# A change to a kernel

A Trainium2 kernel in raw Bass. Each change is traced through the code before it is run; then its result is given, and at the end why.

## The inputs

From the reference program:

~~~python
kernel_name = 'mk_macaron_d1_jaxref_r8_b66e17'
~~~

The reference program's inputs, by name, type and shape:

~~~text
L0_attn_x: float32 [4, 512, 128]
L0_attn_ln1_g: float32 [128]
L0_attn_ln1_b: float32 [128]
L0_attn_wq: float32 [128, 128]
L0_attn_wk: float32 [128, 128]
L0_attn_wv: float32 [128, 128]
L0_attn_wo: float32 [128, 128]
L0_attn_ln2_g: float32 [128]
L0_attn_ln2_b: float32 [128]
L0_attn_w1: float32 [128, 512]
L0_attn_w2: float32 [512, 128]
L0_ffn_router_W: float32 [128, 8]
L0_ffn_router_b: float32 [8]
L0_ffn_W1: float32 [8, 128, 512]
L0_ffn_b1: float32 [8, 512]
L0_ffn_W2: float32 [8, 512, 128]
L0_ffn_b2: float32 [8, 128]
~~~

## The kernel

This version passes the check below. Parts that the changes do not touch are left out, as marked.

~~~python
import numpy as np
import concourse.bass as bass
from concourse import mybir
from contextlib import ExitStack
P = 128
D = 128
B = 4
S = 512
TOK = B * S
T = TOK // P
GT = S // P
NG = T // GT
NE = 8
F = 512
FC = F // P
# ... lines 16 to 19 left out
NT = (TOK + NE * (P - 1)) // P
# ... lines 21 to 28 left out
MEAN_AT, RSTD_AT, TOK_AT, LG_AT = D, D + 1, D + 2, D + 4
# ... lines 30 to 38 left out
EPS = 1e-5
# ... lines 40 to 42 left out
def bc(ap, shape):
    return ap.broadcast_to(list(shape))
def macaron_kernel(nc, x_d, g1_d, b1_d, wq_d, wk_d, wv_d, wo_d, g2_d, b2_d, w1_d, w2_d,
# ... lines 46 to 50 left out
    xn_scr = nc.dram_tensor("xn_scratch", [TOK, D], f32, kind="Internal").ap()
    xn_scr_v = xn_scr.rearrange("(t p) d -> p t d", p=P)
    slot_scr = nc.dram_tensor("slot_scratch", [NT * P, D], f32, kind="Internal").ap()
    slot_scr_v = slot_scr.rearrange("(k p) d -> p k d", p=P)
    row_scr = nc.dram_tensor("row_scratch", [CODES * P, PW], f32, kind="Internal").ap()
# ... lines 56 to 59 left out
    with ctx:
        def sb(name, shape, dt=f32):
            return ctx.enter_context(nc.sbuf_tensor(name, shape, dt))
        def sem(name):
            return ctx.enter_context(nc.semaphore(name))
        x = sb("x", [P, T, D])
        xi = sb("xi", [P, T, D])
        xn = sb("xn", [P, T, D])
        stat = sb("stat", [P, GT, 6])
        mv = sb("mv", [P, T, 2])
# ... lines 70 to 75 stand in the diff
        wo = sb("wo", [D, D])
        w1 = sb("w1", [D, F])
        w2 = sb("w2", [P, FC, D])
        rw = sb("rw", [D, NE])
# ... lines 80 to 87 left out
        before = sb("before", [P, P], bf16)
# ... lines 89 to 94 left out
        mhalf = sb("mhalf", [P, GT, 2])
# ... lines 96 to 146 left out
        h1 = sb("h1", [P, 2, GT, D])
# ... lines 148 to 164 left out
        bank = [ctx.enter_context(nc.psum_tensor(f"bank{i}", [P, 512], f32)) for i in range(8)]
# ... lines 166 to 171 left out
        pool_chain = sem("pool_chain")
# ... lines 173 to 177 left out
        stats_ready = sem("stats_ready")
        rstd_ready = sem("rstd_ready")
# ... lines 180 to 210 left out
        hT_ready = sem("hT_ready")
        y_ps = sem("y_ps")
        y_ready = sem("y_ready")
# ... lines 214 to 221 stand in the diff
        k_ps = sem("k_ps")
        v_ps = sem("v_ps")
        q_out = sem("q_out")
# ... lines 225 to 260 left out
        ex1_ready = sem("ex1_ready")
        o_ready = sem("o_ready")
        out_done = [sem(f"out_done{u}") for u in range(UNROLL)]
# ... lines 264 to 270 stand in the diff
        class Tile:
            def __init__(self, k):
                self.k, self.parity, self.slot = k, k % 2, k % RING
# ... lines 274 to 295 left out
        def row_bank(b, j):
            return bank[(7, 6, 1, 3)[j]] if b + 1 == B else bank[6 + b % 2]
# ... lines 298 to 301 left out
        def _(sp):
# ... lines 303 to 324 left out
            for k in range(NT):
# ... lines 326 to 328 left out
                if k >= UNROLL:
                    sp.wait_ge(y_ready, 1 + k - UNROLL)
# ... lines 331 to 334 left out
            for k in range(NT - UNROLL, NT):
                sp.wait_ge(y_ready, 1 + k)
# ... lines 337 to 362 left out
        def _(pool):
            chain = [0]
            def link(ins):
                chain[0] += 1
                ins.then_inc(pool_chain, 1)
                pool.wait_ge(pool_chain, chain[0])
            g = nc.gpsimd
            g.memset(ident[:, :], 0.0).then_inc(pool_chain, 1)
            g.memset(ones_bf[:, :], 1.0).then_inc(pool_chain, 1)
            g.memset(bmask[:, :, :], 1.0).then_inc(pool_chain, 1)
            g.memset(hmask[:, :], 1.0).then_inc(pool_chain, 1)
            g.memset(before[:, :], 1.0).then_inc(pool_chain, 1)
            g.memset(avg[:, :], 1.0 / D).then_inc(pool_chain, 1)
            g.memset(sel_end[:, :, :], 1.0).then_inc(pool_chain, 1)
            g.memset(sel_gap[:, :, :], 1.0).then_inc(pool_chain, 1)
            g.memset(sel_step[:, :, :], 0.0).then_inc(pool_chain, 1)
            g.memset(add_step[:, 0:1], 0.0).then_inc(pool_chain, 1)
            g.memset(add_step[:, 1:2], float(TPE)).then_inc(pool_chain, 1)
            g.memset(ones_v[:, :], 1.0).then_inc(pool_chain, 1)
            g.memset(whole[:, :], (P - 1.0) / P - 0.498046875).then_inc(pool_chain, 1)
            chain[0] += 13
            g.memset(mhalf[:, :, :], -0.5).then_inc(const_ready, 1)
            pool.wait_ge(pool_chain, chain[0])
# ... lines 386 to 401 left out
            g.tensor_tensor(out=sel_end[:, :, :], in0=sel_end[:, :, :], in1=sel_gap[:, :, :], op=ALU.subtract
# ... lines 403 to 407 left out
            def normaliser(at):
                kind, n = LN[at]
                pool.wait_ge(stats_ready, at + 1)
                a, ts = at % 2, slice(n * GT, (n + 1) * GT)
                v = pay[:, ts, RSTD_AT:RSTD_AT + 1] if kind == "m1" else mv[:, ts, 1:2]
                g.tensor_scalar(vin[:, a, :, 0:1], v, 1.0, EPS, ALU.mult, ALU.add).then_inc(pool_chain, 1)
                chain[0] += 1
                if kind == "m1":
                    pool.wait_ge(pool_chain, chain[0])
                    g.tensor_tensor(out=v, in0=vin[:, a, :, 0:1], in1=mhalf[:, :, 0:1], op=ALU.pow).then_inc(rstd_ready, 1)
                    return
                if kind == "l" or kind == "m0" and n < BY_ACT:
                    g.tensor_scalar(nmean[:, a, :, :], mv[:, ts, 0:1], -1.0, None, ALU.mult).then_inc(pool_chain, 1)
                    chain[0] += 1
                    pool.wait_ge(pool_chain, chain[0])
                    link(g.tensor_tensor(out=rstd[:, ts, 0:1], in0=vin[:, a, :, 0:1], in1=mhalf[:, :, 0:1], op=ALU.pow))
# ... lines 424 to 441 stand in the diff
            for i in range(NG):
                at = where(last_e, ALU.not_equal, -(NE * (i + 1) - 1), [[0, 1]], 1, -float(TPE * (NE - 1)))
                if i + 1 < NG:
# ... lines 445 to 464 left out
            def move_rows():
# ... lines 466 to 472 left out
                link(g.tensor_scalar(eidf[:, :], code[:, :], 1.0 / TPE, 0.5 / TPE - 0.5, ALU.mult, ALU.add))
                link(g.tensor_scalar(eidf[:, :], eidf[:, :], MAGIC, MAGIC, ALU.add, ALU.subtract))
                g.tensor_scalar(eid[:, :], eidf[:, :], NE - 1.0, None, ALU.min).then_inc(eid_ready, 1)
                pool.wait_ge(xn_stored, 16 * NG)
                pool.wait_ge(src_ready, 1)
                for k in range(NT):
# ... lines 479 to 488 stand in the diff
                                         ).then_inc(yb_in[group], 16)
            def residuals(b):
                pool.wait_ge(h2_ready, b + 1)
                g.tensor_tensor(out=xi[:, b * GT:(b + 1) * GT, :], in0=xi[:, b * GT:(b + 1) * GT, :],
                                in1=x[:, b * GT:(b + 1) * GT, :], op=ALU.add).then_inc(res_ready, 1)
            def scatter_rows(b, part=range(GT)):
                pool.wait_ge(pos_ready, b + 1)
                for j in part:
# ... lines 497 to 499 left out
            def store_rows():
                for k in range(NT):
                    t = Tile(k)
                    pool.wait_ge(o_ready, k + 1)
                    g.indirect_dma_start(
                        out=out_rows, in_=ysb[:, k, :], in_offset=None, bounds_check=TOK - 1, oob_is_err=False,
# ... lines 506 to 520 stand in the diff
            for b in range(B):
                normaliser(LN_AT["l", b] - 1)
            for b in range(B - 1):
                residuals(b)
            normaliser(LN_AT["m1", 0] - 1)
            residuals(B - 1)
            pool.wait_ge(fill_done, 16 * len(range(0, FILL, T * D)))
            for b in range(1, B):
                scatter_rows(b - 1, range(GT // 2))
                normaliser(LN_AT["m1", b] - 1)
                scatter_rows(b - 1, range(GT // 2, GT))
            scatter_rows(B - 1)
            store_rows()
        @block.scalar
        def _(act):
            A = nc.scalar.activation
            def take_xn(m, g):
                act.wait_ge(xnT_ps, m * NG + g + 1)
                A(xnT[:, g * GT:(g + 1) * GT, :], bank[xn_bank(m, g)][:, :], ACT.Copy).then_inc(xnT_ready, 1)
            def take_last_xn():
                for n, bk in enumerate((0, 4)):
                    act.wait_ge(xnT_ps, 2 * NG + n)
                    A(xnT[:, T - GT + 2 * n:T - GT + 2 * n + 2, :], bank[bk][:, 2 * n * P:(2 * n + 2) * P], ACT.Copy
                      ).then_inc(xnT_ready, 1)
            def exponentials():
                act.wait_ge(lg_ready, picks(0))
                A(ex[:, :, :], lg[:, :, :], ACT.Exp).then_inc(ex_ready, 1)
            def chances(k):
                t = Tile(k)
                act.wait_ge(xp_in[t.ahead], 16 * (1 + t.round))
                A(ex1[:, t.ahead, :], Xp[:, t.ahead, LG_AT:PW], ACT.Exp).then_inc(ex1_ready, 1)
            def experts(m):
                for k in range(NT):
# ... lines 554 to 556 left out
                    for c in range(FC):
                        if k + 1 == NT and c % 2 == 0:
                            act.wait_ge(last_ps, m * FC // 2 + 1 + c // 2)
                        last = A(hT[:, t.slot, c * P:(c + 1) * P], up_bank(k, c)[:, c * P:(c + 1) * P],
                                 ACT.Relu, scale=0.5 if m else 1.0, bias=ewc[t.ahead][:, B1_AT + c:B1_AT + c + 1])
# ... lines 562 to 567 stand in the diff
                    last = A(xn[:, t, :], x[:, t, :], ACT.Identity, scale=rstd[:, t, 0:1], bias=shift[:, t, 0:1])
                last.then_inc(xn_by_act, 1)
# ... lines 570 to 575 stand in the diff
            take_xn(0, 2)
            take_xn(0, 3)
            renormalise(1)
            for g in range(BY_ACT):
# ... lines 580 to 584 left out
            act.wait_ge(w_in, 16 * 10)
            act.wait_ge(ones_ready, 1)
            def norm1(b):
                act.wait_ge(h1T_ps, b + 1)
# ... lines 589 to 600 stand in the diff
            def take_kv(b):
                s = b % 2
                act.wait_ge(k_ps, b + 1)
                A(ek[:, s, :, :], bank[3][:, :].rearrange("p (t d) -> p t d", d=D), ACT.Exp)
                A(rk[:, s, :, :], bank[3][:, :].rearrange("p (t d) -> p t d", d=D), ACT.Relu).then_inc(k_out, 1)
                act.wait_ge(v_ps, b + 1)
                A(vx[:, s, :, 0:D], bank[4][:, :].rearrange("p (t d) -> p t d", d=D), ACT.Copy).then_inc(v_out, 1)
            def take_q(b):
                s = b % 2
                act.wait_ge(q_ps, b + 1)
                A(eq[:, s, :], bank[2][:, :], ACT.Exp)
                A(rq[:, s, :], bank[2][:, :], ACT.Relu).then_inc(q_out, 1)
            def normal2(b):
                act.wait_ge(rstd_ready, LN_AT["l", b])
                for t in range(b * GT, (b + 1) * GT):
                    last = A(h1[:, b % 2, t % GT, :], xi[:, t, :], ACT.Identity, scale=rstd[:, t, 0:1], bias=shift[:, t, 0:1])
                last.then_inc(h2_ready, 1)
            def norm2(b):
                if b == 0:
                    act.wait_ge(gb_ready, 1)
                act.wait_ge(h2T_ps, b + 1)
                A(h1T[:, b % 2, :], bank[0][:, :], ACT.Identity, scale=gb[:, 2:3], bias=gb[:, 3:4]
                  ).then_inc(h2T_ready, 1)
            def lookup(b, chunks=range(FC)):
# ... lines 625 to 655 stand in the diff
            lookup(1, range(2))
            norm2(2)
            lookup(1, range(2, FC))
            norm2(3)
# ... lines 660 to 667 left out
            nc.scalar.preload_act_table(ACT.Exp)
# ... lines 669 to 679 left out
        def _(pe):
            mm = nc.tensor.matmul
            def keep_warm(n):
                for _ in range(n):
                    mm(bank[2][:, :], ones_bf[:, :], bc(ones_bf[:, :].unsqueeze(1), [P, 4, P]), start=True, stop=True)
            pe.wait_ge(const_ready, 2)
            keep_warm(WARM_START // 2)
            def turn_xn(m, g):
                if m == 0:
                    pe.wait_ge(x_in[g], 16)
                else:
                    pe.wait_ge(x3_ready, g + 1)
                    pe.wait_ge(h2T_ready, B)
# ... lines 693 to 724 left out
            def ranks():
# ... lines 726 to 730 left out
                def spread(t):
                    return bc(oh[:, t, :].unsqueeze(1), [P, T - 1 - t, NE])
# ... lines 733 to 743 left out
            def tile_list():
# ... lines 745 to 747 left out
                keep_warm(2)
                pe.wait_ge(inv_ready, 1)
                mm(bank[6][:, 0:NT], ones_v[0:NV - 1, :], inv[0:NV - 1, :], start=True, stop=True).then_inc(code_ps, 1)
            def ranks1(b):
                ts = slice(b * GT, (b + 1) * GT)
# ... lines 753 to 760 left out
                mm(R, before[:, :], oh[:, ts, :], start=False, stop=False, skip_group_check=True)
                if b >= 1:
                    pe.wait_ge(ohsum_ready, b)
                    mm(R, ones_bf[:, :], bc(ohsum[:, :].unsqueeze(1), [P, GT, NE]), start=False, stop=False,
                       skip_group_check=True)
                for j in range(GT - 1):
                    last = mm(R[:, (j + 1) * NE:GT * NE], ones_bf[:, :],
                              bc(oh[:, b * GT + j, :].unsqueeze(1), [P, GT - 1 - j, NE]),
                              start=False, stop=j == GT - 2, skip_group_check=True)
                last.then_inc(rank1_ps, 1)
            def tile_list1():
# ... lines 772 to 775 left out
                keep_warm(2)
# ... lines 777 to 781 left out
                keep_warm(2)
# ... lines 783 to 790 left out
            def experts(m, e):
# ... lines 792 to 809 left out
                def down(k):
                    t = Tile(k)
                    pe.wait_ge(hT_ready, m * NT + 1 + t.k)
                    if k + 1 == NT:
                        pe.wait_ge(o_ready if m else y_ready, t.k - 1)
# ... lines 815 to 819 left out
                if m == 1:
                    keep_warm(3)
# ... lines 822 to 836 left out
            for g in range(NG):
                keep_warm(2)
# ... lines 839 to 843 left out
            keep_warm(8)
            ranks()
            keep_warm(2)
            tile_list()
            keep_warm(WARM_ROUTE // 2)
            sources()
            keep_warm(WARM_GATHER // 2)
            pe.wait_ge(eid_ready, 1)
            e = load_list(pe, eid[0:1, 0:NT], NE - 1)
            keep_warm(2)
# ... lines 854 to 864 stand in the diff
            def keys_values(b):
                pe.wait_ge(h1T_ready, b + 1)
                if b >= 1:
                    pe.wait_ge(v_out, b)
                for bk, at, done in ((3, 0, k_ps), (4, D, v_ps)):
                    for j in range(GT):
                        last = mm(bank[bk][:, j * D:(j + 1) * D], h1T[:, b % 2, j * P:(j + 1) * P],
                                  wkv[:, at:at + D], start=True, stop=True)
# ... lines 873 to 884 left out
            def numerators(b):
                s = b % 2
                pe.wait_ge(KVm_ready, b + 1)
                pe.wait_ge(phiq_ready, b + 1)
                if b >= 1:
                    pe.wait_ge(x2_ready, b)
                for j in range(GT):
                    last = mm(bank[6 + j // 2][:, (j % 2) * (D + H):(j % 2 + 1) * (D + H)],
                              phiq[:, s, j * P:(j + 1) * P], KVm[:, s, :], start=True, stop=True)
                last.then_inc(num_ps, 1)
# ... lines 895 to 905 left out
            def turn2(b):
# ... lines 907 to 909 left out
                for j in range(GT):
                    last = nc.tensor.transpose(bank[0][:, j * P:(j + 1) * P], h1[:, b % 2, j, :], ident[:, :])
# ... lines 912 to 920 left out
            def down2(b):
                if b >= 2:
                    pe.wait_ge(x3_ready, 3 if b + 1 == B else b - 1)
                pe.wait_ge(act_ready, (b + 1) * FC)
                for j in range(GT):
                    if j == 1 and b >= 1:
                        logits(1, b - 1)
                    if j == GT - 1 and b >= 1:
                        ranks1(b - 1)
                        if b + 1 == B:
# ... lines 931 to 935 left out
                    if j + 1 == GT or b + 1 == B:
                        last.then_inc(w2_ps, 1)
            turn1(0)
            keys_values(0)
# ... lines 940 to 949 stand in the diff
                    turn2(0)
                    up2(0, range(3))
                turn_att(b)
                if more:
# ... lines 954 to 962 left out
            for b in range(1, B):
                if b + 1 < B:
# ... lines 965 to 969 left out
            keep_warm(1)
            turn_last(3)
            keep_warm(4)
            logits_last(1)
            keep_warm(5)
            ranks1(NG - 1)
            tile_list1()
            keep_warm(WARM_ROUTE // 2)
            pe.wait_ge(list_ready, 1)
            e = load_list(pe, lists[0:1, 0, :], NE - 1)
            keep_warm(12)
            experts(1, e)
        @block.vector
        def _(dve):
            chain = [0]
            v = nc.vector
            def link(ins):
                chain[0] += 1
                ins.then_inc(dve_chain, 1)
                dve.wait_ge(dve_chain, chain[0])
            def later(ins):
                chain[0] += 1
                ins.then_inc(dve_chain, 1)
                return chain[0]
            def statistics(kind, n, src, at=mv):
                for j in range(GT):
                    last = v.bn_stats(stat[:, j, :], src[:, n * GT + j, :])
                link(last)
                for j in range(GT):
                    last = v.bn_aggr(at[:, n * GT + j, :], stat[:, j, :])
                last.then_inc(stats_ready, 1)
                dve.wait_ge(stats_ready, LN_AT[kind, n])
            def normalise(dst, src, n):
                for j in range(GT):
                    t = n * GT + j
                    last = v.tensor_scalar(dst(j), src[:, t, :], mv[:, t, 0:1], rstd[:, t, 0:1],
                                           ALU.subtract, ALU.mult)
                return last
            def pick(m, g, n=1):
                ts, nt = slice(g * GT, (g + n) * GT), n * GT
                lg_at = pay[:, ts, LG_AT:PW] if m else lg[:, ts, :]
                scale = pay[:, ts, RSTD_AT:RSTD_AT + 1] if m else rstd[:, ts, 0:1]
                dve.wait_ge(logits_ps, m * NG + g + n)
                dve.wait_ge(rstd_ready, LN_AT[f"m{m}", g + n - 1])
                link(v.tensor_tensor(out=lg_at,
                                     in0=bank[logits_bank(m, g)][:, 0:nt * NE].rearrange("p (t e) -> p t e", e=NE),
                                     in1=bc(scale, [P, nt, NE]), op=ALU.mult))
                link(v.tensor_tensor(out=lg_at, in0=lg_at,
                                     in1=bc(rb[:, :].unsqueeze(1), [P, nt, NE]), op=ALU.add))
                link(v.tensor_reduce(lmax[:, ts], lg_at, AX, ALU.max))
                v.tensor_tensor(out=lg_at, in0=lg_at, in1=bc(lmax[:, ts].unsqueeze(2), [P, nt, NE]),
                                op=ALU.subtract).then_inc(lg_ready, 1)
# ... lines 1022 to 1024 left out
                link(v.scalar_tensor_tensor(out=key[:, ts, :], in0=lg_at, scalar=0.0,
                                            in1=bc(prefer[:, :].unsqueeze(1), [P, nt, NE]),
                                            op0=ALU.is_ge, op1=ALU.mult))
                link(v.tensor_reduce(kmax[:, ts], key[:, ts, :], AX, ALU.max))
                v.tensor_tensor(out=oh[:, ts, :], in0=key[:, ts, :], in1=bc(kmax[:, ts].unsqueeze(2), [P, nt, NE]),
                                op=ALU.is_equal).then_inc(oh_ready, 1)
            def gates():
                dve.wait_ge(ex_ready, 1)
                link(v.tensor_reduce(psum_e[:, :], ex[:, :, :], AX, ALU.add))
                link(v.reciprocal(gate[:, :], psum_e[:, :]))
                link(v.tensor_scalar(gate[:, :], gate[:, :], 0.5, None, ALU.mult))
            def row_hits(tiles):
                for t in tiles:
                    v.tensor_scalar(inr[:, t, :], rowid[:, :], rf[:, t:t + 1], token1[:, t:t + 1],
                                    ALU.is_equal, ALU.mult).then_inc(inr_ready, 1)
            def list_sources():
                dve.wait_ge(src_ps, 1)
                v.tensor_scalar(srcu[:, :], bank[4][:, 0:NT], 1.0, 0.0, ALU.subtract, ALU.max).then_inc(src_ready, 1)
            def route():
# ... lines 1044 to 1048 left out
                link(v.tensor_scalar(tcol[:, :], bank[5][0:NV, 0:1], 1.0 / P, (P - 1.0) / P - 0.498046875,
                                     ALU.mult, ALU.add))
                v.tensor_scalar(tcol[:, :], tcol[:, :], MAGIC, MAGIC, ALU.add, ALU.subtract).then_inc(tcol_ready, 1)
                dve.wait_ge(rank_ps, 1)
                R = bank[3]
                link(v.tensor_tensor(out=v3[:, :, :], in0=R[:, 0:T * NE].rearrange("p (t e) -> p t e", e=NE),
                                     in1=bc(ecap[:, :].unsqueeze(1), [P, T, NE]), op=ALU.add))
                v3_done = later(v.tensor_tensor(out=v3[:, :, :], in0=v3[:, :, :], in1=oh[:, :, :], op=ALU.mult))
                dve.wait_ge(dve_chain, v3_done)
                link(v.tensor_reduce(pos[:, :], v3[:, :, :], AX, ALU.add))
                link(v.tensor_scalar(qf[:, :], pos[:, :], 1.0 / P, -0.498046875, ALU.mult, ALU.add))
                dve.wait_ge(steps_ps, 1)
                steps_done = later(v.tensor_tensor(out=steps[:, :], in0=bank[5][0:NV, 2:4], in1=add_step[:, :], op=ALU.add))
                qf_done = later(v.tensor_scalar(qf[:, :], qf[:, :], MAGIC, MAGIC, ALU.add, ALU.subtract))
                dve.wait_ge(dve_chain, steps_done)
                v.tensor_scalar(inv[:, :], tileid[0:NV, :], steps[:, 0:1], steps[:, 1:2], ALU.is_ge, ALU.mult
                                ).then_inc(inv_ready, 1)
                dve.wait_ge(dve_chain, qf_done)
                link(v.scalar_tensor_tensor(out=rf[:, :], in0=qf[:, :], scalar=-float(P), in1=pos[:, :],
                                            op0=ALU.mult, op1=ALU.add))
                row_hits(range(2))
                dve.wait_ge(code_ps, 1)
                v.tensor_tensor(out=code[:, :], in0=bank[6][:, 0:NT], in1=tileid[:, :], op=ALU.add
                                ).then_inc(code_ready, 1)
                dve.wait_ge(code_ready, 1)
                v.tensor_tensor(out=inq[:, :, :], in0=bc(code[:, :].unsqueeze(1), [P, T, NT]),
                                in1=bc(qf[:, :].unsqueeze(2), [P, T, NT]), op=ALU.is_equal).then_inc(inq_ready, 1)
                row_hits(range(2, T))
                list_sources()
                link(v.tensor_tensor(out=kq[:, :, :], in0=inq[:, :, :], in1=bc(tileid[:, :].unsqueeze(1), [P, T, NT]),
                                     op=ALU.mult))
                link(v.tensor_reduce(ktok[:, :], kq[:, :, :], AX, ALU.add))
                v.scalar_tensor_tensor(out=posu[:, :], in0=ktok[:, :], scalar=float(P), in1=rf[:, :],
                                       op0=ALU.mult, op1=ALU.add).then_inc(posu_ready, 1)
                gates()
            def place(b):
                ts = slice(b * GT, (b + 1) * GT)
                R = bank[5][:, GT * NE:2 * GT * NE].rearrange("p (t e) -> p t e", e=NE)
                dve.wait_ge(rank1_ps, b + 1)
                link(v.tensor_tensor(out=v3[:, ts, :], in0=R, in1=oh[:, ts, :], op=ALU.mult))
                with nc.allow_low_precision(reason="a sum of one whole number below 2 to the 14 and zeros"):
                    v.tensor_reduce(posu1[:, ts], v3[:, ts, :], AX, ALU.add).then_inc(pos_ready, 1)
                if b + 1 < NG:
                    with nc.allow_low_precision(reason="sums of up to 16 ones"):
                        v.tensor_reduce(ohsum[:, :], oh[:, 0:(b + 1) * GT, :].rearrange("p t e -> p e t"), AX, ALU.add
# ... lines 1094 to 1097 left out
            def list_tiles():
                dve.wait_ge(counts_ps, 2)
                link(v.scalar_tensor_tensor(out=tcol1[:, :], in0=bank[4][0:NV1, 0:1], scalar=1.0 / P, in1=whole[:, :],
                                            op0=ALU.mult, op1=ALU.add))
                v.tensor_scalar(tcol1[:, :], tcol1[:, :], MAGIC, MAGIC, ALU.add, ALU.subtract).then_inc(tcol_ready, 1)
                dve.wait_ge(steps_ps, 2)
                link(v.tensor_tensor(out=steps1[:, :], in0=bank[4][0:NV1, 2:4], in1=add_step[0:NV1, :], op=ALU.add))
                v.tensor_scalar(inv1[:, :], tileid[0:NV1, :], steps1[:, 0:1], steps1[:, 1:2], ALU.is_ge, ALU.mult
                                ).then_inc(inv_ready, 1)
                dve.wait_ge(code_ps, 2)
                link(v.tensor_tensor(out=code[:, :], in0=bank[6][:, 0:NT], in1=tileid[:, :], op=ALU.add))
                v.tensor_scalar(lists[:, 1, :], code[:, :], CODES - 1.0, None, ALU.min).then_inc(codes_ready, 1)
                link(v.tensor_scalar(eidf[:, :], code[:, :], 1.0 / TPE, 0.5 / TPE - 0.5, ALU.mult, ALU.add))
                link(v.tensor_scalar(eidf[:, :], eidf[:, :], MAGIC, MAGIC, ALU.add, ALU.subtract))
                v.tensor_scalar(lists[:, 0, :], eidf[:, :], NE - 1.0, None, ALU.min).then_inc(list_ready, 1)
            def experts(m):
# ... lines 1114 to 1117 left out
                def take_y(k):
                    t = Tile(k)
                    dve.wait_ge(y_ps, m * NT + 1 + t.k)
                    if m == 0:
                        v.tensor_tensor(out=ysb[:, t.k, :], in0=bank[4 + t.parity][:, 0:D],
                                        in1=ewc[t.ahead][:, B2_AT:W2_AT], op=ALU.add).then_inc(y_ready, 1)
                    else:
                        dve.wait_ge(dve_chain, rest_done[k])
                        v.scalar_tensor_tensor(out=ysb[:, k, :], in0=bank[4 + t.parity][:, 0:D],
                                               scalar=gate1[:, k:k + 1], in1=ysb[:, k, :], op0=ALU.mult, op1=ALU.add
                                               ).then_inc(o_ready, 1)
                def normal(k):
# ... lines 1130 to 1133 left out
                    v.tensor_scalar(Xg[:, t.ahead, :], Xp[:, t.ahead, 0:D], Xp[:, t.ahead, MEAN_AT:MEAN_AT + 1],
                                    Xp[:, t.ahead, RSTD_AT:RSTD_AT + 1], ALU.subtract, ALU.mult).then_inc(xg_ready, 1)
                rest_done = {}
                def rest_of_rows(k):
                    t = Tile(k)
                    dve.wait_ge(ex1_ready, k + 1)
                    link(v.tensor_reduce(sum1[:, k:k + 1], ex1[:, t.ahead, :], AX, ALU.add))
                    link(v.reciprocal(gate1[:, k:k + 1], sum1[:, k:k + 1]))
                    rest_done[k] = later(v.scalar_tensor_tensor(
                        out=ysb[:, k, :], in0=ewc[t.ahead][:, B2_AT:W2_AT], scalar=gate1[:, k:k + 1],
                        in1=Xp[:, t.ahead, 0:D], op0=ALU.mult, op1=ALU.add))
# ... lines 1145 to 1153 left out
                for k in range(NT):
                    if m == 1 and k + 3 < NT:
                        normal(k + 3)
                    if k + 2 < NT:
                        take_x(k + 2)
# ... lines 1159 to 1164 stand in the diff
                g = tiles[0] // GT
                if tiles[0] % GT == 0:
                    dve.wait_ge(yb_in[g], 16 * GT)
                for t in tiles:
                    x_done = v.scalar_tensor_tensor(out=x[:, t, :], in0=Yg[:, t, :], scalar=gate[:, t:t + 1],
                                                    in1=x[:, t, :], op0=ALU.mult, op1=ALU.add)
                link(x_done)
                for t in tiles:
# ... lines 1173 to 1187 stand in the diff
            def renormalise(g):
                dve.wait_ge(rstd_ready, LN_AT["m0", g])
                normalise(lambda j: xn[:, g * GT + j, :], x, g).then_inc(xn_ready, 1)
            dve.wait_ge(const_ready, 2)
            for i in range(NG):
                last = v.tensor_reduce(sums[:, i, :], ident[:, 0:(NG - i) * GT * NE].rearrange("p (t e) -> p e t", e=NE),
                                       AX, ALU.add)
# ... lines 1195 to 1198 left out
            v.tensor_tensor(out=rwc[:, :], in0=rw[:, :], in1=bank[4][:, 0:NE], op=ALU.subtract).then_inc(rwc_ready, 1)
# ... lines 1200 to 1203 left out
            pick(0, 2, 2)
            renormalise(3)
            dve.wait_ge(eb1_T, 1)
            v.tensor_copy(ew[:, :, B1_AT:B2_AT], bank[7][:, 0:NE * FC].rearrange("p (e c) -> p e c", c=FC)
# ... lines 1208 to 1219 stand in the diff
                s = b % 2
                dve.wait_ge(k_out, b + 1)
                phi(phik[:, s, :, :], ek[:, s, :, :], rk[:, s, :, :], phik_ready)
            def phi_q(b):
                s = b % 2
                dve.wait_ge(q_out, b + 1)
                phi(phiq[:, s, :], eq[:, s, :], rq[:, s, :], phiq_ready)
            def mask_kv(b):
                s = b % 2
                if b == 0:
                    dve.wait_ge(const_ready, 13)
                dve.wait_ge(kvsum_ps, b + 1)
                v.tensor_tensor(out=KVm[:, s, 0:D], in0=bank[5][:, 0:D], in1=bmask[:, :, :].rearrange("p h e -> p (h e)"),
                                op=ALU.mult)
                v.tensor_scalar(KVm[:, s, D:D + H], hmask[:, :], bank[5][:, D:D + 1], None, ALU.mult
                                ).then_inc(KVm_ready, 1)
            def divide(b):
                s = b % 2
                dve.wait_ge(num_ps, b + 1)
                nd = [bank[6 + j][:, 0:2 * (D + H)].rearrange("p (t n) -> p t n", t=2) for j in range(2)]
                for j in range(2):
                    last = v.tensor_scalar(den[:, s, 2 * j:2 * j + 2, :], nd[j][:, :, D:D + H], 1e-6, None, ALU.add)
                link(last)
                link(v.reciprocal(rden[:, s, :, :], den[:, s, :, :]))
                for j in range(2):
                    ts = slice(2 * j, 2 * j + 2)
                    last = v.tensor_tensor(
                        out=att[:, s, ts, :].rearrange("p t (h e) -> p t h e", e=DH),
                        in0=nd[j][:, :, 0:D].rearrange("p t (h e) -> p t h e", e=DH),
                        in1=bc(rden[:, s, ts, :].unsqueeze(3), [P, 2, H, DH]), op=ALU.mult)
                last.then_inc(att_ready, 1)
            def residual(b):
                dve.wait_ge(wo_ps, b + 1)
                dve.wait_ge(xi_ready, b + 1)
                xb = xi[:, b * GT:(b + 1) * GT, :]
                v.tensor_tensor(out=xb, in0=bank[6][:, :].rearrange("p (t d) -> p t d", d=D), in1=xb, op=ALU.add
                                ).then_inc(x2_ready, 1)
            def begin2(b):
                dve.wait_ge(x2_ready, b + 1)
                statistics("l", b, xi)
            def quantise(b, chunks=range(FC)):
                for c in chunks:
                    n = b * FC + c
                    dve.wait_ge(u_ps, n + 1)
                    if b >= 1:
# ... lines 1265 to 1294 stand in the diff
                if b >= 1:
                    pick(1, b - 1)
                    place(b - 1)
                dve.wait_ge(w2_ps, b + 1)
                dve.wait_ge(res_ready, b + 1)
                v.tensor_tensor(out=pay[:, b * GT:(b + 1) * GT, 0:D],
                                in0=bank[6 + b % 2][:, :].rearrange("p (t d) -> p t d", d=D),
                                in1=xi[:, b * GT:(b + 1) * GT, :], op=ALU.add).then_inc(x3_ready, 1)
                dve.wait_ge(x3_ready, b + 1)
                statistics("m1", b, pay[:, :, 0:D], pay[:, :, MEAN_AT:RSTD_AT + 1])
            def last_rows(j):
                t = T - GT + j
                dve.wait_ge(w2_ps, B + j)
                v.tensor_tensor(out=pay[:, t, 0:D], in0=row_bank(B - 1, j)[:, j * P:(j + 1) * P], in1=xi[:, t, :], op=ALU.add
                                ).then_inc(x3_ready, 1)
                dve.wait_ge(x3_ready, B + j)
                return later(v.bn_stats(stat[:, j, :], pay[:, t, 0:D]))
            dve.wait_ge(res_ready, B)
# ... lines 1313 to 1318 left out
            for j in range(GT):
                last = v.bn_aggr(pay[:, T - GT + j, MEAN_AT:RSTD_AT + 1], stat[:, j, :])
            last.then_inc(stats_ready, 1)
            dve.wait_ge(stats_ready, LN_AT["m1", B - 1])
# ... lines 1323 to 1330 left out
_OUTS = [((B, S, D), 'float32')]
def kernel(**inputs):
# ... lines 1333 to 1338 left out
    for name in _INS:
        a = _np.ascontiguousarray(inputs[name])
        arrays[f"in_{name}_dram"] = a
        args.append(nc.dram_tensor(f"in_{name}_dram", a.shape, _mybir.dt.from_np(a.dtype), kind="ExternalInput").ap())
    for i, (shape, dtype) in enumerate(_OUTS):
        dt = _mybir.dt.from_np(_np.dtype(dtype))
        args.append(nc.dram_tensor(f"out_{i}_dram", shape, dt, kind="ExternalOutput").ap())
# ... lines 1346 to 1349 left out
~~~

## The check

Each version is built for the chip and then run in the instruction-level simulator with its race detector on. The run must end, and the outputs must be finite and agree with the reference within bounds. A version can fail by a data race, a semaphore race, a deadlock, NaN or inf, wrong values, a read of memory that it has not written, or a refusal by the build. The simulator fills memory that was never written with NaN and refuses most reads of bytes that still belong to an earlier tile.

## Change 1, to the kernel above

~~~diff
--- before.py
+++ after.py
@@ -70,6 +70,10 @@
         vin = sb("vin", [P, 2, GT, 2])
         rstd = sb("rstd", [P, T, 2])
         nmean = sb("nmean", [P, 2, GT, 1])
+        avar = sb("avar", [P, T, 2])
+        alog = sb("alog", [P, T, 2])
+        aguess = sb("aguess", [P, T, 2])
+        astep = sb("astep", [P, GT, 2])
         shift = sb("shift", [P, T, 2])
         wq = sb("wq", [D, D])
         wkv = sb("wkv", [D, 2 * D])
@@ -214,8 +218,11 @@
         y_stored = [sem(f"y_stored{g}") for g in range(NG)]
         w2_in = sem("w2_in")
         yb_in = [sem(f"yb_in{g}") for g in range(NG)]
+        a_var = sem("a_var")
+        a_log = sem("a_log")
+        a_guess = sem("a_guess")
+        a_ready = sem("a_ready")
         h1_ready = sem("h1_ready")
-        h1_half_ready = sem("h1_half_ready")
         h1T_ps = sem("h1T_ps")
         h1T_ready = sem("h1T_ready")
         q_ps = sem("q_ps")
@@ -264,7 +271,7 @@
         PICKS = [[(0, 2), (2, 2)], [(g, 1) for g in range(NG)]]
         def picks(m, g=NG - 1):
             return m * len(PICKS[0]) + 1 + [first + n > g for first, n in PICKS[m]].index(True)
-        LN = [(kind, b) for kind in ("m0", "a", "l", "m1") for b in range(B)]
+        LN = [(kind, b) for kind in ("m0", "l", "m1") for b in range(B)]
         LN_AT = {k: i + 1 for i, k in enumerate(LN)}
         def uses(ahead):
             return len(range(ahead, NT, UNROLL))
@@ -424,18 +431,9 @@
                     g.tensor_tensor(out=shift[:, ts, 0:1], in0=rstd[:, ts, 0:1], in1=nmean[:, a, :, :],
                                     op=ALU.mult).then_inc(rstd_ready, 1)
                     return
-                if kind != "a":
-                    pool.wait_ge(pool_chain, chain[0])
-                    g.tensor_tensor(out=rstd[:, ts, 0:1], in0=vin[:, a, :, 0:1], in1=mhalf[:, :, 0:1], op=ALU.pow
-                                    ).then_inc(rstd_ready, 1)
-                    return
-                g.tensor_scalar(vin[:, a, :, 1:2], v, 1.0 + EPS, EPS * EPS, ALU.mult, ALU.add).then_inc(pool_chain, 1)
-                g.tensor_scalar(nmean[:, a, :, :], mv[:, ts, 0:1], -1.0, None, ALU.mult).then_inc(pool_chain, 1)
-                chain[0] += 2
                 pool.wait_ge(pool_chain, chain[0])
-                link(g.tensor_tensor(out=rstd[:, ts, :], in0=vin[:, a, :, :], in1=mhalf[:, :, :], op=ALU.pow))
-                g.tensor_tensor(out=shift[:, ts, :], in0=rstd[:, ts, :], in1=bc(nmean[:, a, :, :], [P, GT, 2]),
-                                op=ALU.mult).then_inc(rstd_ready, 1)
+                g.tensor_tensor(out=rstd[:, ts, 0:1], in0=vin[:, a, :, 0:1], in1=mhalf[:, :, 0:1], op=ALU.pow
+                                ).then_inc(rstd_ready, 1)
             pool.wait_ge(const_ready, 2)
             for at in range(NG):
                 normaliser(at)
@@ -479,10 +477,10 @@
                     gather(k)
                 g.memset(xn[:, :, :], 1.0).then_inc(fill_ready, 1)
                 pool.wait_ge(posu_ready, 1)
-            def bring_back(group, part=range(GT)):
+            def bring_back(group):
                 pool.wait_ge(y_stored[group], 16 * tiles_of(group))
                 here = slot_scr[0:UPTO[group] * P, :]
-                for j in part:
+                for j in range(GT):
                     t = group * GT + j
                     g.indirect_dma_start(out=Yg[:, t, :], out_offset=None, in_=here,
                                          in_offset=bass.IndirectOffsetOnAxis(ap=posu[:, t:t + 1], axis=0)
@@ -506,15 +504,8 @@
                         out_offset=bass.IndirectOffsetOnAxis(ap=Xp[:, t.ahead, TOK_AT:TOK_AT + 1].bitcast(u32), axis=0)
                         ).then_inc(out_done[t.ahead], 16)
             move_rows()
-            bring_back(0)
-            bring_back(1)
-            normaliser(LN_AT["a", 0] - 1)
-            bring_back(2)
-            normaliser(LN_AT["a", 1] - 1)
-            bring_back(3, range(GT // 2))
-            normaliser(LN_AT["a", 2] - 1)
-            bring_back(3, range(GT // 2, GT))
-            normaliser(LN_AT["a", 3] - 1)
+            for b in range(B):
+                bring_back(b)
             pool.wait_ge(w_in, 16 * 10)
             g.tensor_scalar(gb[:, 2:4], gb[:, 2:4], 10.0, None, ALU.mult).then_inc(gb_ready, 1)
             g.tensor_scalar(ew[:, :, B1_AT:W2_AT], ew[:, :, B1_AT:W2_AT], 0.5, None, ALU.mult).then_inc(b2_halved, 1)
@@ -562,6 +553,14 @@
                     last.then_inc(hT_ready, 1)
                     if m == 1:
                         chances(k)
+                    elif k == 20:
+                        guess_rstd(0)
+            def guess_rstd(b):
+                ts = slice(b * GT, (b + 1) * GT)
+                act.wait_ge(a_var, 2 * (b + 1))
+                A(alog[:, ts, :], avar[:, ts, :], ACT.Ln).then_inc(a_log, 1)
+                act.wait_ge(a_log, b + 1)
+                A(aguess[:, ts, :], alog[:, ts, :], ACT.Exp, scale=-0.5).then_inc(a_guess, 1)
             def renormalise(g):
                 act.wait_ge(rstd_ready, LN_AT["m0", g])
                 for t in range(g * GT, (g + 1) * GT):
@@ -570,6 +569,7 @@
             def store_xn(g):
                 wait_xn(act, g)
                 act.dma_start(xn_scr_v[:, g * GT:(g + 1) * GT, :], xn[:, g * GT:(g + 1) * GT, :]).then_inc(xn_stored, 16)
+            nc.scalar.preload_act_table_set("natural_log_exp_and_others")
             take_xn(0, 0)
             take_xn(0, 1)
             renormalise(0)
@@ -589,12 +589,12 @@
                 A(h1T[:, b % 2, :], bank[0][:, :], ACT.Identity, scale=gb[:, 0:1], bias=gb[:, 1:2]
                   ).then_inc(h1T_ready, 1)
             def normal1(b):
-                act.wait_ge(rstd_ready, LN_AT["a", b])
-                for t in range(b * GT, (b + 1) * GT if b else GT // 2):
+                act.wait_ge(a_ready, b + 1)
+                for t in range(b * GT, (b + 1) * GT):
                     last = A(h1[:, b % 2, t % GT, :], x[:, t, :], ACT.Identity, scale=rstd[:, t, 1:2], bias=shift[:, t, 1:2])
                 last.then_inc(h1_ready, 1)
             def attention_input(b):
-                act.wait_ge(rstd_ready, LN_AT["a", b])
+                act.wait_ge(a_ready, b + 1)
                 for t in range(b * GT, (b + 1) * GT):
                     last = A(xi[:, t, :], x[:, t, :], ACT.Identity, scale=rstd[:, t, 0:1], bias=shift[:, t, 0:1])
                 last.then_inc(xi_ready, 1)
@@ -625,31 +625,40 @@
                 for c in chunks:
                     act.wait_ge(level_ready, b * FC + c + 1)
                     A(actT[:, b % 2, c, :], level[:, c, :], ACT.Gelu_apprx_tanh, scale=0.1).then_inc(act_ready, 1)
-            normal1(0)
-            norm1(0)
-            take_kv(0)
-            normal1(1)
-            take_q(0)
-            for b in range(B):
-                if b + 1 < B:
-                    norm1(b + 1)
-                if b == 0:
-                    attention_input(0)
-                if b + 1 < B:
-                    if b + 2 < B:
-                        normal1(b + 2)
-                    take_kv(b + 1)
-                else:
-                    norm2(0)
-                    normal2(1)
-                    normal2(2)
+            def take_att(b):
                 act.wait_ge(attT_ps, b + 1)
                 A(attT[:, b % 2, :], bank[1][:, :], ACT.Copy).then_inc(attT_ready, 1)
-                if b + 1 < B:
-                    take_q(b + 1)
-                    attention_input(b + 1)
-                if b + 2 == B:
-                    normal2(0)
+            normal1(0)
+            guess_rstd(1)
+            norm1(0)
+            normal1(1)
+            take_kv(0)
+            take_q(0)
+            norm1(1)
+            attention_input(0)
+            take_kv(1)
+            take_att(0)
+            guess_rstd(2)
+            take_q(1)
+            normal1(2)
+            attention_input(1)
+            norm1(2)
+            take_kv(2)
+            take_att(1)
+            take_q(2)
+            guess_rstd(3)
+            normal1(3)
+            attention_input(2)
+            norm1(3)
+            take_kv(3)
+            take_att(2)
+            take_q(3)
+            attention_input(3)
+            normal2(0)
+            norm2(0)
+            normal2(1)
+            normal2(2)
+            take_att(3)
             norm2(1)
             lookup(0)
             normal2(3)
@@ -854,11 +863,9 @@
             pe.wait_ge(w2_in, 16 * NE)
             experts(0, e)
             pe.wait_ge(w_in, 16 * 10)
-            keep_warm(6)
+            keep_warm(2)
             def turn1(b):
                 pe.wait_ge(h1_ready, b + 1)
-                if b == 0:
-                    pe.wait_ge(h1_half_ready, 1)
                 for j in range(GT):
                     last = nc.tensor.transpose(bank[0][:, j * P:(j + 1) * P], h1[:, b % 2, j, :], ident[:, :])
                 last.then_inc(h1T_ps, 1)
@@ -940,10 +947,12 @@
             queries(0)
             for b in range(B):
                 more = b + 1 < B
+                if b == 0:
+                    turn1(1)
                 sum_kv(b)
-                if more:
+                numerators(b)
+                if b >= 1 and more:
                     turn1(b + 1)
-                numerators(b)
                 if more:
                     keys_values(b + 1)
                 else:
@@ -1159,6 +1168,8 @@
                     if m == 1:
                         rest_of_rows(k)
                     take_y(k)
+                    if m == 0 and k == 20:
+                        finish_rstd(0)
                     if m == 0 and k in BACK:
                         take_back(BACK[k])
             def take_back(tiles):
@@ -1173,15 +1184,35 @@
                     stat_done = v.bn_stats(stat[:, t % GT, :], x[:, t, :])
                 if (tiles[-1] + 1) % GT == 0:
                     link(stat_done)
-                    for t in range(g * GT, (g + 1) * GT):
-                        mv_done = v.bn_aggr(mv[:, t, :], stat[:, t % GT, :])
-                    mv_done.then_inc(stats_ready, 1)
+                    first_variances(g)
+            def first_variances(b):
+                ts = slice(b * GT, (b + 1) * GT)
+                for j in range(GT):
+                    last = v.bn_aggr(mv[:, b * GT + j, :], stat[:, j, :])
+                link(last)
+                v.tensor_scalar(avar[:, ts, 0:1], mv[:, ts, 1:2], 1.0, EPS, ALU.mult, ALU.add).then_inc(a_var, 1)
+                v.tensor_scalar(avar[:, ts, 1:2], mv[:, ts, 1:2], 1.0 + EPS, EPS * EPS, ALU.mult, ALU.add).then_inc(a_var, 1)
+            def first_statistics(b):
+                for j in range(GT):
+                    last = v.bn_stats(stat[:, j, :], x[:, b * GT + j, :])
+                link(last)
+                first_variances(b)
+            def finish_rstd(b):
+                ts = slice(b * GT, (b + 1) * GT)
+                dve.wait_ge(a_guess, b + 1)
+                link(v.scalar_tensor_tensor(out=astep[:, :, :], in0=aguess[:, ts, :], scalar=-0.5, in1=aguess[:, ts, :],
+                                            op0=ALU.mult, op1=ALU.mult))
+                link(v.tensor_tensor(out=astep[:, :, :], in0=astep[:, :, :], in1=avar[:, ts, :], op=ALU.mult))
+                link(v.scalar_tensor_tensor(out=rstd[:, ts, :], in0=astep[:, :, :], scalar=1.5, in1=aguess[:, ts, :],
+                                            op0=ALU.add, op1=ALU.mult))
+                v.scalar_tensor_tensor(out=shift[:, ts, :], in0=rstd[:, ts, :], scalar=-1.0,
+                                       in1=bc(mv[:, ts, 0:1], [P, GT, 2]), op0=ALU.mult, op1=ALU.mult).then_inc(a_ready, 1)
             def combine(g):
                 dve.wait_ge(yb_in[g], 16 * GT)
                 for t in range(g * GT, (g + 1) * GT):
                     last = v.scalar_tensor_tensor(out=x[:, t, :], in0=Yg[:, t, :], scalar=gate[:, t:t + 1],
                                                   in1=x[:, t, :], op0=ALU.mult, op1=ALU.add)
-                return last
+                link(last)
             def begin0(g):
                 dve.wait_ge(x_in[g], 16)
                 statistics("m0", g, x)
@@ -1208,12 +1239,6 @@
                           ).then_inc(ebias_ready, 1)
             route()
             experts(0)
-            def begin(b):
-                if b < 2:
-                    dve.wait_ge(stats_ready, LN_AT["a", b])
-                    return
-                link(combine(b))
-                statistics("a", b, x)
             def phi(dst, e, r, done):
                 v.scalar_tensor_tensor(out=dst, in0=e, scalar=1.0, in1=r, op0=ALU.min, op1=ALU.add).then_inc(done, 1)
             def phi_k(b):
@@ -1265,30 +1290,38 @@
                         dve.wait_ge(act_ready, n - FC + 1)
                     v.tensor_scalar(level[:, c, :], hidden_bank(c)[:, :], -float(HALF), HALF - 1.0, ALU.max, ALU.min
                                     ).then_inc(level_ready, 1)
-            begin(0)
-            dve.wait_ge(rstd_ready, LN_AT["a", 0])
-            for t in range(GT // 2, GT):
-                last = v.tensor_scalar(h1[:, 0, t, :], x[:, t, :], mv[:, t, 0:1], rstd[:, t, 1:2], ALU.subtract, ALU.mult)
-            last.then_inc(h1_half_ready, 1)
-            begin(1)
+            finish_rstd(1)
             phi_k(0)
-            begin(2)
             phi_q(0)
-            for b in range(B):
-                mask_kv(b)
-                if b >= 1:
-                    begin2(b - 1)
-                divide(b)
-                if b + 1 < B:
-                    phi_k(b + 1)
-                if b == 0:
-                    begin(3)
-                if b + 1 == B:
-                    quantise(0, range(3))
-                residual(b)
-                if b + 1 < B:
-                    phi_q(b + 1)
-            begin2(B - 1)
+            mask_kv(0)
+            combine(2)
+            divide(0)
+            first_statistics(2)
+            phi_k(1)
+            finish_rstd(2)
+            residual(0)
+            phi_q(1)
+            mask_kv(1)
+            combine(3)
+            divide(1)
+            first_statistics(3)
+            phi_k(2)
+            residual(1)
+            phi_q(2)
+            finish_rstd(3)
+            mask_kv(2)
+            begin2(0)
+            divide(2)
+            phi_k(3)
+            begin2(1)
+            residual(2)
+            phi_q(3)
+            mask_kv(3)
+            begin2(2)
+            divide(3)
+            quantise(0, range(3))
+            residual(3)
+            begin2(3)
             quantise(0, range(3, FC))
             for b in range(B - 1):
                 quantise(b + 1)
~~~

### Trace

1. Hunks in order.
- New SBUF: `avar`, `alog`, `aguess` are [P,16,2] (128 bytes per partition each) and `astep` is [P,4,2] (32 bytes).
- New semaphores `a_var`, `a_log`, `a_guess`, `a_ready`; `h1_half_ready` is gone.
- `LN` loses kind "a", so it has 12 entries: m0 1–4, l 5–8, m1 9–12.
- Pool `normaliser` drops the "a" branch; `bring_back` loses `part`; its five calls become four consecutive ones.
- ACT gains `guess_rstd`, called at k == 20 in `experts`, and a table preload; `normal1` and `attention_input` wait on `a_ready`; the attention sequence is unrolled.
- PE drops the half wait and warm-up matmuls, puts `turn1(1)` before `sum_kv(0)` and later `turn1(b+1)` after `numerators(b)`.
- DVE gains `first_variances`, `first_statistics`, `finish_rstd`; `combine` links itself; the attention sequence is unrolled.

2. Does the renumbering hold? Previously `stats_ready` got one increment per LN entry. `take_back` no longer increments it and `statistics("a")` is gone, so increments are m0 ×4, l ×4, m1 ×4. `begin2(0)` waits 5 through `LN_AT["l", 0]`, and Pool's `normaliser(4)` waits `at + 1` = 5. `rstd_ready` follows likewise: four, then 5 for `normal2(0)`. In `normaliser`, an m0 group past `BY_ACT` still reaches `pool.wait_ge(pool_chain, chain[0])` and the pow. The counts agree.

3. Is the arithmetic right? Variance v gives `avar` = v+e and v(1+e)+e², the same two radicands the removed Pool code used. `Ln` then `Exp` with scale -0.5 gives g near a^-1/2. `astep` = -0.5g², times a, then (astep+1.5)·g: one Newton step. `shift` = -rstd·mean, with the mean broadcast to [P,4,2]. This matches the old product with `nmean`. The old DVE half of h1 computed (x-mean)·rstd, equal to ACT's scale and bias form.

4. Are DVE's dependent operations fenced? The Trainium skill's Vector page says the pipeline drain does not make a same-engine read-after-write safe. In `first_variances`, `link(last)` stands between `bn_aggr` and the `avar` reads of `mv`; in `finish_rstd` each of three results is linked before its reader. `take_back` and `first_statistics` link the last `bn_stats`, whose queue is strict FIFO. `combine` ends with `link(last)`, and `divide` stands before `first_statistics`. On ACT, `a_log` is waited before `Exp` reads `alog`.

5. Can `a_var` or `a_guess` be met by the wrong increment? DVE alone increments `a_var`, two per group in order 0,1,2,3; ACT waits 2,4,6,8 in that order. `a_guess` and `a_ready` have one producer and one increment per group. No ambiguity appears.

6. The k == 20 calls: NT = (2048+1016)//128 = 23, so k = 20 exists. ACT waits `a_var` 2 after its tile-20 `hT_ready`; DVE waits `a_guess` 1 after `take_y(20)`, before `take_back(BACK[20])`. Group 0 must thus finish in `BACK` at k ≤ 19. The table is among the left-out lines. If that holds, DVE's earlier tiles need only hT up to 20, already issued by ACT, and Pool's `bring_back(0)` waits only stores of done tiles. The old `begin(b < 2)` shows groups 0 and 1 finish inside `experts`; group 0's exact key remains unseen. For group 1, `guess_rstd(1)` follows `normal1(0)` and `finish_rstd(1)` follows `experts(0)`, so it closes.

7. First attention trip. ACT: `normal1(0)`, guess 1, `norm1(0)` on h1T_ps 1, `normal1(1)` on a_ready 2. PE: `turn1(0)`, kv 0, q 0, `turn1(1)` on h1_ready 2. DVE `finish_rstd(1)` precedes `phi_k(0)`, so a_ready 2 comes without PE. ACT then takes kv 0 and q 0; DVE makes phik, phiq, `mask_kv(0)` on kvsum 1; PE numerators 0; `divide(0)`. `phi_k(1)` needs ACT `take_kv(1)`, whose `norm1(1)` is fed by `turn1(1)`. ACT `take_att(0)` needs `divide(0)`, which is earlier on DVE. `guess_rstd(2)` needs a_var 6 from `first_statistics(2)`, before `finish_rstd(2)`. No cycle in the printed waits.

8. Middle trip, b=1. `numerators(1)` waits x2_ready 1, given by `residual(0)`, before `mask_kv(1)`. Then `turn1(2)` waits h1_ready 3: `normal1(2)` after `take_q(1)` and a_ready 3. `phi_k(2)` waits k_out 3, past `norm1(2)`. `guess_rstd(3)` wants a_var 8, from `first_statistics(3)`, before `finish_rstd(3)`. `turn1(3)` follows the same pattern on a_ready 4.

9. Last trip. PE at b=3: `numerators(3)` needs x2_ready 3 from `residual(2)`, then `turn2(0)` needs `normal2(0)`, on rstd 5 from `begin2(0)`. ACT `normal2(2)` waits rstd 7 before `take_att(3)`: `begin2(2)` stands before `divide(3)`, so no loop. `up2(0)` gets h2T_ready from `norm2(0)`, ahead of `take_att(3)`. `quantise(0, range(3))` then `residual(3)` follow.

10. Reuse of buffers. h1[0]: `normal1(2)` overwrites what `turn1(0)` read, closed by h1T_ps 1 in `norm1(0)`; `normal2(2)` comes after `norm2(0)` waited h2T_ps 1. h1T: `norm1(2)` follows `take_kv(0)` and `take_q(0)`; `norm1(3)` follows `take_kv(1)` and `take_q(1)`. Bank 0: `turn1(2)` follows `keys_values(1)`, which waited h1T_ready 2; `turn1(3)` follows `keys_values(2)` with 3. Bank 5: `sum_kv(1)` follows `numerators(0)`, which waited KVm_ready 1. Reordered accesses stay fenced.

11. `rstd` has three writers. DVE's write of group b follows ACT's renormalise reads through `a_guess`, a later completion on ACT's FIFO. Pool's l write of column 0 follows `attention_input(b)` through xi_ready, `residual`, x2_ready, `begin2`, stats_ready. Column 1 is read only by `normal1`, and no later writer is printed.

12. Removed Pool waits: scaling `ew` by 0.5 used to follow the "a" normalisers. Now it follows all four `bring_back` waits on `y_stored`, which should mean all tiles have been computed and stored; `tiles_of` is not printed. `x` reads in `residuals` remain behind h2_ready.

13. Legality: every new DVE operand is SBUF fp32; Ln and Exp share `natural_log_exp_and_others` per the ScalarE page. Whether `preload_act_table_set` is a builder method is not shown. SBUF grows 416 bytes; semaphores grow by three.

14. No fault is established. The riskiest new access is DVE's write of `rstd` in `finish_rstd`, closed by `dve.wait_ge(a_guess, b + 1)`. Remaining risk is an early k == 20 wait against the unseen `BACK`, then the preload name. The forecast is a pass.

Verdict before the run: it passes the check (chance of passing: 80 in 100).

### Result

The version failed with a data race.

~~~text
PsumBankConflict: PSUM bank conflict (core 0): PE WRITE(bank4) and the earlier DVE READ(bank4) both use PSUM bank 4, partitions 0-31, and nothing orders them: the earlier instruction is DVE instruction #174 and engine PE is only synchronized with DVE instructions through #173.
Prior Instruction I-4518 : DVE TensorTensor wait:S[y_ps]>=23 out=[dt.float32@ysb_set+2816:[[2944, 128], [1, 128]]] in=[dt.float32@bank4_set:[[512, 128], [1, 128]], dt.float32@ewc_own_set+4380:[[5152, 128], [1, 128]]] op=AluOpType.add  update:S[y_ready]++1
Current Instruction I-2875 :  PE Matmult out=[dt.float32@bank4_set:[[512, 128], [1, 128]]] in=[dt.float32@wkv_set+128:[[256, 128], [1, 128]], dt.float32@h1T_set:[[1024, 128], [1, 128]]] start_tensor_calc=True stop_tensor_calc=True tile_size=(128, 128) tile_position=(0, 0) 
~~~

## Trying a fix

PE's matmul into `bank4` from `wkv_set+128` and the start of `h1T` is the first value matmul of `keys_values(0)`. DVE instruction #174, which waits `y_ps` >= 23, is `take_y(22)`; it reads that bank because 22 is even. PE knows DVE only through #173. The removed `pe.wait_ge(h1_half_ready, 1)` was raised after DVE's `experts(0)`, so it covered #174. Now `turn1(0)` rests on `h1_ready`, hence on `a_ready` from `finish_rstd(0)` at k == 20, two tiles before that read. PE must wait for `y_ready` at NT = 23 before writing the bank. A wait in `keys_values(0)` keeps `turn1(0)` ahead of the last tiles; one in `turn1` would not. Bank 5 needs none: `phi_k(0)`, which feeds `sum_kv(0)`, follows DVE's whole expert loop.

~~~diff
--- before.py
+++ after.py
@@ -872,4 +872,6 @@
             def keys_values(b):
                 pe.wait_ge(h1T_ready, b + 1)
+                if b == 0:
+                    pe.wait_ge(y_ready, NT)
                 if b >= 1:
                     pe.wait_ge(v_out, b)
~~~

Each m = 0 `take_y` raises `y_ready` once, so 23 is reached exactly when `take_y(22)` has finished reading bank 4. Its inputs come from PE's earlier down matmuls, and `finish_rstd(0)` ahead of it needs only ACT, so the wait closes no cycle. No semaphore or memory is added. A second ordering lost with the half wait, in a left-out use of a bank, could still show; the printed uses suggest a pass. Chance of passing: 85 in 100.

The patched version passed the check.

The pass confirms the cure on the simulator; the patched version was not run on a chip. The wait also holds the key matmuls into bank 3, a bank that `take_y(22)` does not read. The try's "keeps `turn1(0)` ahead of the last tiles" is false: PE issues every matmul of `experts(0, e)` first, so `turn1(0)` escapes only the wait for the last bias add. That bank 5 needs no wait guessed at `sum_kv`, which is left out.

## Why change 1 failed

The Trainium skill's PSUM page says a TensorE write and a VectorE read of one bank and quadrant at once raise `PSUM_COLLISION` and spoil the read; with no order, a chip run is exposed too (not run). Before the change, an increment that followed the whole loop on DVE's FIFO queue covered the last bias add, though its wait named only half of h1.

The trace in hindsight. Step 1 recorded that "PE drops the half wait", and no later step asked what that wait had ordered. Step 12 listed removed waits for Pool only. Step 10 closed with "Reordered accesses stay fenced" after checking h1, h1T, bank 0 and bank 5, and never visited bank 4. Step 7 followed `finish_rstd(1)` but did not ask which DVE instruction `a_ready` 1 comes from, and step 6 examined the early call for deadlock only.

PE's own `down` wait, `t.k - 1`, reaches only `y_ready` 21 at the last tile, so it could not stand in for the wait that went; the patched version asks for NT. `guess_rstd(1)` before `norm1(0)` adds `a_var` 4 to the chain, which is likely what carries PE past the k == 20 call and still short of the last bias add.

Step 14 named DVE's write of `rstd` as the riskiest access, which was the wrong one. Step 11's "Column 1 is read only by `normal1`" is too strong, since the `shift` product in `finish_rstd` reads `rstd[:, ts, :]`; that read is linked and did no harm. The counts in steps 2, 5 and 13 hold.

To carry over. When a change signals a consumer chain from inside a producer loop and removes a wait that stood after that loop, take the last iterations' accesses, PSUM reads among them, and check which remaining chain of waits orders each before the next access by another engine that conflicts with it: in PSUM, one to the same bank and quadrant; in SBUF, one to the same bytes where either of the two writes.
